# Vector-engine ordering around the shared scan-input buffer in the selective-scan loop

A Trainium2 kernel in raw Bass, reviewed for correctness before it was run.

## The reference

~~~python
import numpy as np
import jax
import jax.numpy as jnp
def _softmax(x, axis=-1):
    return jax.nn.softmax(x, axis=axis)
def _gelu(x):
    return jax.nn.gelu(x, approximate=True)
def _silu(x):
    return jax.nn.silu(x)
def _sigmoid(x):
    return jax.nn.sigmoid(x)
def _layernorm(x, axis=-1, eps=1e-05):
    m = jnp.mean(x, axis=axis, keepdims=True)
    v = jnp.var(x, axis=axis, keepdims=True)
    return (x - m) / jnp.sqrt(v + eps)
def _scatter_add(tgt, idx, src, axis=0):
    return tgt.at[idx].add(src)
def _segment_sum(src, seg, n):
    return jax.ops.segment_sum(src, seg, n)
kernel_name = 'mk_decoder_preln_d1_seqx_r8_63ef2a'
def setup_inputs(seed: int=0):
    np.random.seed(seed)
    _w = jnp.asarray
    def _rec_inputs():
        import jax
        import jax.numpy as jnp
        _rk = jax.random.key(seed)
        x = 7.22e-05 + 1 * jax.random.normal(jax.random.fold_in(_rk, 1), (16, 256, 128), jnp.float32)
        _lenS = 256 - jax.random.randint(jax.random.fold_in(_rk, 7), (16,), 0, max(1, 256 // 4) + 1, jnp.int32)
        _lenS2 = 64 - jax.random.randint(jax.random.fold_in(_rk, 8), (16,), 0, max(1, 64 // 4) + 1, jnp.int32)
        _ctx_1024P = jax.random.normal(jax.random.fold_in(_rk, 11), (16, 16, 128), jnp.float32)
        _ctx_1024c = jax.random.dirichlet(jax.random.fold_in(_rk, 511), 0.3 * jnp.ones((16,), jnp.float32), (16, 64))
        _ctx_1024t = jnp.einsum('bsk,bkd->bsd', _ctx_1024c, _ctx_1024P)
        _ctx_1024t = _ctx_1024t * jax.lax.rsqrt(jnp.mean(jnp.square(_ctx_1024t)) + 1e-12) * 0.953939
        ctx_1024 = 4.13588e-05 + 0.999923 * (_ctx_1024t + 0.3 * jax.random.normal(jax.random.fold_in(_rk, 611), (16, 64, 128), jnp.float32))
        _validS = jnp.arange(256)[None, :] < _lenS[:, None]
        _validS2 = jnp.arange(64)[None, :] < _lenS2[:, None]
        _causal = jnp.tril(jnp.ones((256, 256), dtype=bool))
        mask_1x1xSxS2_ik0 = jnp.where(jnp.broadcast_to(_validS2[0:1, None, None, :], (1, 1, 256, 64)), 0, 1).astype(jnp.int32)
        return (x, ctx_1024, mask_1x1xSxS2_ik0)
    x, ctx_1024, mask_1x1xSxS2_ik0 = _rec_inputs()
    def _L0_attn_setup():
        import jax, jax.numpy as jnp
        import numpy as np
        from jax import lax
        D_MODEL = 128
        D_INNER = 256
        D_STATE = 16
        D_CONV = 4
        DT_RANK = 64
        B, L = (2, 256)
        LN_EPS = 1e-05
        def _layernorm(x, g, b):
            mu = jnp.mean(x, axis=-1, keepdims=True)
            var = jnp.mean(jnp.square(x - mu), axis=-1, keepdims=True)
            return (x - mu) * lax.rsqrt(var + LN_EPS) * g + b
        def _selective_scan(x_h, dt, Bm, Cm, A):
            b = x_h.shape[0]
            xs = (jnp.swapaxes(x_h, 0, 1), jnp.swapaxes(dt, 0, 1), jnp.swapaxes(Bm, 0, 1), jnp.swapaxes(Cm, 0, 1))
            h0 = jnp.zeros((b, D_INNER, D_STATE), x_h.dtype)
            def step(ht, inp):
                x_t, dt_t, B_t, C_t = inp
                dA = jnp.exp(dt_t[..., None] * A)
                dB = dt_t[..., None] * B_t[:, None, :]
                ht = dA * ht + dB * x_t[..., None]
                y_t = jnp.sum(ht * C_t[:, None, :], axis=-1)
                return (ht, y_t)
            _, ys = lax.scan(step, h0, xs)
            return jnp.swapaxes(ys, 0, 1)
        key = jax.random.key(seed)
        ks = jax.random.split(key, 10)
        s = 0.02
        x = jax.random.normal(ks[0], (B, L, D_MODEL), dtype=jnp.float32)
        ln_g = jnp.ones((D_MODEL,), jnp.float32)
        ln_b = jnp.zeros((D_MODEL,), jnp.float32)
        W_in = jax.random.normal(ks[1], (2 * D_INNER, D_MODEL)) * s
        W_x = jax.random.normal(ks[2], (DT_RANK + 2 * D_STATE, D_INNER)) * s
        W_dt = jax.random.normal(ks[3], (D_INNER, DT_RANK)) * s
        b_dt = jax.random.normal(ks[4], (D_INNER,)) * s
        W_out = jax.random.normal(ks[5], (D_MODEL, D_INNER)) * s
        conv_w = jax.random.normal(ks[6], (D_INNER, 1, D_CONV)) * s
        conv_b = jnp.zeros((D_INNER,), jnp.float32)
        A_log = jnp.log(jnp.tile(jnp.arange(1, D_STATE + 1, dtype=jnp.float32), (D_INNER, 1)))
        D_param = jnp.ones((D_INNER,), jnp.float32)
        alpha = jnp.full((1,), 0.5, jnp.float32)
        return dict(x=x, ln_g=ln_g, ln_b=ln_b, W_in=W_in, W_x=W_x, W_dt=W_dt, b_dt=b_dt, W_out=W_out, conv_w=conv_w, conv_b=conv_b, A_log=A_log, D_param=D_param, alpha=alpha)
    _L0_attn_all = _L0_attn_setup()
    _L0_attn_in = {k: v for k, v in _L0_attn_all.items() if k in ('ln_g', 'ln_b', 'W_in', 'W_x', 'W_dt', 'b_dt', 'W_out', 'conv_w', 'conv_b', 'A_log', 'D_param', 'alpha')}
    del _L0_attn_all
    def _L0_xattn_setup():
        import jax, jax.numpy as jnp
        import numpy as np
        D_MODEL = 128
        N_HEAD = 16
        BATCH = 4
        SEQ = 256
        key = jax.random.key(seed)
        ks = jax.random.split(key, 12)
        s = 1.0 / np.sqrt(D_MODEL)
        inp = {'q': jax.random.normal(ks[0], (BATCH, SEQ, D_MODEL), jnp.float32), 'k': jax.random.normal(ks[1], (BATCH, SEQ, D_MODEL), jnp.float32), 'v': jax.random.normal(ks[2], (BATCH, SEQ, D_MODEL), jnp.float32), 'mask': jnp.tril(jnp.ones((SEQ, SEQ), jnp.int32))[None, None, :, :], 'w_q': jax.random.normal(ks[3], (D_MODEL, D_MODEL), jnp.float32) * s, 'b_q': jax.random.normal(ks[4], (D_MODEL,), jnp.float32) * s, 'w_k': jax.random.normal(ks[5], (D_MODEL, D_MODEL), jnp.float32) * s, 'b_k': jax.random.normal(ks[6], (D_MODEL,), jnp.float32) * s, 'w_v': jax.random.normal(ks[7], (D_MODEL, D_MODEL), jnp.float32) * s, 'b_v': jax.random.normal(ks[8], (D_MODEL,), jnp.float32) * s, 'w_o': jax.random.normal(ks[9], (D_MODEL, D_MODEL), jnp.float32) * s, 'b_o': jax.random.normal(ks[10], (D_MODEL,), jnp.float32) * s}
        return inp
    _L0_xattn_all = _L0_xattn_setup()
    _L0_xattn_in = {k: v for k, v in _L0_xattn_all.items() if k in ('w_q', 'b_q', 'w_k', 'b_k', 'w_v', 'b_v', 'w_o', 'b_o')}
    del _L0_xattn_all
    def _L0_ffn_setup():
        import jax, jax.numpy as jnp
        import numpy as np
        N_EMBD = 128
        N_EXPERTS = 8
        TOP_K = 2
        B, T = (4, 256)
        key = jax.random.key(seed)
        ks = jax.random.split(key, 8)
        C, E, H = (N_EMBD, N_EXPERTS, 4 * N_EMBD)
        s_in = 1.0 / np.sqrt(C)
        s_hid = 1.0 / np.sqrt(H)
        x = jax.random.normal(ks[0], (B, T, C), dtype=jnp.float32)
        W1 = jax.random.uniform(ks[1], (E, C, H), minval=-s_in, maxval=s_in, dtype=jnp.float32)
        b1 = jax.random.uniform(ks[2], (E, H), minval=-s_in, maxval=s_in, dtype=jnp.float32)
        W2 = jax.random.uniform(ks[3], (E, H, C), minval=-s_hid, maxval=s_hid, dtype=jnp.float32)
        b2 = jax.random.uniform(ks[4], (E, C), minval=-s_hid, maxval=s_hid, dtype=jnp.float32)
        Wg = jax.random.uniform(ks[5], (C, E), minval=-s_in, maxval=s_in, dtype=jnp.float32)
        bg = jax.random.uniform(ks[6], (E,), minval=-s_in, maxval=s_in, dtype=jnp.float32)
        return {'x': x, 'W1': W1, 'b1': b1, 'W2': W2, 'b2': b2, 'Wg': Wg, 'bg': bg}
    _L0_ffn_all = _L0_ffn_setup()
    _L0_ffn_in = {k: v for k, v in _L0_ffn_all.items() if k in ('W1', 'b1', 'W2', 'b2', 'Wg', 'bg')}
    del _L0_ffn_all
    return {'x': x, 'ctx_1024': ctx_1024, 'mask_1x1xSxS2_ik0': mask_1x1xSxS2_ik0, 'L0_attn_ln_g': _L0_attn_in['ln_g'], 'L0_attn_ln_b': _L0_attn_in['ln_b'], 'L0_attn_W_in': _L0_attn_in['W_in'], 'L0_attn_W_x': _L0_attn_in['W_x'], 'L0_attn_W_dt': _L0_attn_in['W_dt'], 'L0_attn_b_dt': _L0_attn_in['b_dt'], 'L0_attn_W_out': _L0_attn_in['W_out'], 'L0_attn_conv_w': _L0_attn_in['conv_w'], 'L0_attn_conv_b': _L0_attn_in['conv_b'], 'L0_attn_A_log': _L0_attn_in['A_log'], 'L0_attn_D_param': _L0_attn_in['D_param'], 'L0_attn_alpha': _L0_attn_in['alpha'], 'L0_xattn_w_q': _L0_xattn_in['w_q'], 'L0_xattn_b_q': _L0_xattn_in['b_q'], 'L0_xattn_w_k': _L0_xattn_in['w_k'], 'L0_xattn_b_k': _L0_xattn_in['b_k'], 'L0_xattn_w_v': _L0_xattn_in['w_v'], 'L0_xattn_b_v': _L0_xattn_in['b_v'], 'L0_xattn_w_o': _L0_xattn_in['w_o'], 'L0_xattn_b_o': _L0_xattn_in['b_o'], 'L0_ffn_W1': _L0_ffn_in['W1'], 'L0_ffn_b1': _L0_ffn_in['b1'], 'L0_ffn_W2': _L0_ffn_in['W2'], 'L0_ffn_b2': _L0_ffn_in['b2'], 'L0_ffn_Wg': _L0_ffn_in['Wg'], 'L0_ffn_bg': _L0_ffn_in['bg']}
def reference(x, ctx_1024, mask_1x1xSxS2_ik0, L0_attn_ln_g, L0_attn_ln_b, L0_attn_W_in, L0_attn_W_x, L0_attn_W_dt, L0_attn_b_dt, L0_attn_W_out, L0_attn_conv_w, L0_attn_conv_b, L0_attn_A_log, L0_attn_D_param, L0_attn_alpha, L0_xattn_w_q, L0_xattn_b_q, L0_xattn_w_k, L0_xattn_b_k, L0_xattn_w_v, L0_xattn_b_v, L0_xattn_w_o, L0_xattn_b_o, L0_ffn_W1, L0_ffn_b1, L0_ffn_W2, L0_ffn_b2, L0_ffn_Wg, L0_ffn_bg):
    import jax
    import jax.numpy as jnp
    def _L0_attn_ref(x, ln_g, ln_b, W_in, W_x, W_dt, b_dt, W_out, conv_w, conv_b, A_log, D_param, alpha):
        import jax, jax.numpy as jnp
        import numpy as np
        from jax import lax
        D_MODEL = 128
        D_INNER = 256
        D_STATE = 16
        D_CONV = 4
        DT_RANK = 64
        B, L = (2, 256)
        LN_EPS = 1e-05
        def _layernorm(x, g, b):
            mu = jnp.mean(x, axis=-1, keepdims=True)
            var = jnp.mean(jnp.square(x - mu), axis=-1, keepdims=True)
            return (x - mu) * lax.rsqrt(var + LN_EPS) * g + b
        def _selective_scan(x_h, dt, Bm, Cm, A):
            b = x_h.shape[0]
            xs = (jnp.swapaxes(x_h, 0, 1), jnp.swapaxes(dt, 0, 1), jnp.swapaxes(Bm, 0, 1), jnp.swapaxes(Cm, 0, 1))
            h0 = jnp.zeros((b, D_INNER, D_STATE), x_h.dtype)
            def step(ht, inp):
                x_t, dt_t, B_t, C_t = inp
                dA = jnp.exp(dt_t[..., None] * A)
                dB = dt_t[..., None] * B_t[:, None, :]
                ht = dA * ht + dB * x_t[..., None]
                y_t = jnp.sum(ht * C_t[:, None, :], axis=-1)
                return (ht, y_t)
            _, ys = lax.scan(step, h0, xs)
            return jnp.swapaxes(ys, 0, 1)
        residual = x
        h = _layernorm(x, ln_g, ln_b)
        x_and_res = h @ W_in.T
        x_h, res = jnp.split(x_and_res, [D_INNER], axis=-1)
        xc = jnp.swapaxes(x_h, 1, 2)
        xc = lax.conv_general_dilated(xc, conv_w, window_strides=(1,), padding=[(D_CONV - 1, 0)], dimension_numbers=('NCH', 'OIH', 'NCH'), feature_group_count=D_INNER)
        xc = xc + conv_b[None, :, None]
        x_h = jax.nn.silu(jnp.swapaxes(xc, 1, 2))
        x_dbl = x_h @ W_x.T
        dt, Bm, Cm = jnp.split(x_dbl, [DT_RANK, DT_RANK + D_STATE], axis=-1)
        dt = jax.nn.softplus(dt @ W_dt.T + b_dt)
        A = -jnp.exp(A_log)
        y = _selective_scan(x_h, dt, Bm, Cm, A) + x_h * D_param
        y = y * jax.nn.silu(res)
        out = y @ W_out.T
        return residual + alpha * out
    def _L0_xattn_ref(q, k, v, mask, w_q, b_q, w_k, b_k, w_v, b_v, w_o, b_o):
        import jax, jax.numpy as jnp
        import numpy as np
        D_MODEL = 128
        N_HEAD = 16
        BATCH = 4
        SEQ = 256
        batch, q_len, d_model = q.shape
        k_len = k.shape[1]
        n_d = d_model // N_HEAD
        qh = (q @ w_q.T + b_q).reshape(batch, q_len, N_HEAD, n_d).transpose(0, 2, 1, 3)
        kh = (k @ w_k.T + b_k).reshape(batch, k_len, N_HEAD, n_d).transpose(0, 2, 1, 3)
        vh = (v @ w_v.T + b_v).reshape(batch, k_len, N_HEAD, n_d).transpose(0, 2, 1, 3)
        score = jnp.einsum('bhqd,bhkd->bhqk', qh, kh) / jnp.sqrt(jnp.float32(n_d))
        score = jnp.where(mask == 0, jnp.float32(-1000000000.0), score)
        attn = jax.nn.softmax(score, axis=-1)
        out = jnp.einsum('bhqk,bhkd->bhqd', attn, vh)
        out = out.transpose(0, 2, 1, 3).reshape(batch, q_len, d_model)
        return out @ w_o.T + b_o
    def _L0_ffn_ref(x, W1, b1, W2, b2, Wg, bg):
        import jax, jax.numpy as jnp
        import numpy as np
        N_EMBD = 128
        N_EXPERTS = 8
        TOP_K = 2
        B, T = (4, 256)
        gate_scores = jax.nn.softmax(jnp.einsum('btc,ce->bte', x, Wg) + bg, axis=-1)
        h = jax.nn.relu(jnp.einsum('btc,ech->bteh', x, W1) + b1)
        expert_out = jnp.einsum('bteh,ehc->btec', h, W2) + b2
        topk_scores, topk_idx = jax.lax.top_k(gate_scores, TOP_K)
        top_probs = jax.nn.softmax(topk_scores, axis=-1)
        sel = jnp.take_along_axis(expert_out, topk_idx[..., None], axis=2)
        out = jnp.sum(sel * top_probs[..., None], axis=2)
        return out
    x = x + _L0_attn_ref(_layernorm(x, axis=-1), L0_attn_ln_g, L0_attn_ln_b, L0_attn_W_in, L0_attn_W_x, L0_attn_W_dt, L0_attn_b_dt, L0_attn_W_out, L0_attn_conv_w, L0_attn_conv_b, L0_attn_A_log, L0_attn_D_param, L0_attn_alpha)
    x = x + _L0_xattn_ref(_layernorm(x, axis=-1), ctx_1024, ctx_1024, mask_1x1xSxS2_ik0, L0_xattn_w_q, L0_xattn_b_q, L0_xattn_w_k, L0_xattn_b_k, L0_xattn_w_v, L0_xattn_b_v, L0_xattn_w_o, L0_xattn_b_o)
    x = x + _L0_ffn_ref(_layernorm(x, axis=-1), L0_ffn_W1, L0_ffn_b1, L0_ffn_W2, L0_ffn_b2, L0_ffn_Wg, L0_ffn_bg)
    return x
_drawn_inputs = setup_inputs
def setup_inputs(seed=0):
    import zlib
    import numpy as np
    out = dict(_drawn_inputs(seed))
    spreads = {'L0_attn_ln_g': (1.0, 0.6),
     'L0_attn_ln_b': (0.0, 0.8),
     'L0_attn_conv_b': (0.0, 0.8),
     'L0_attn_D_param': (1.0, 0.6)}
    factors = {'L0_attn_W_in': 8.0,
     'L0_attn_W_x': 8.0,
     'L0_attn_W_dt': 8.0,
     'L0_attn_b_dt': 8.0,
     'L0_attn_W_out': 8.0,
     'L0_attn_conv_w': 8.0,
     'L0_attn_A_log': 8.0,
     'L0_xattn_b_q': 27.968,
     'L0_xattn_b_k': 200.0,
     'L0_ffn_b1': 200.0,
     'L0_ffn_b2': 200.0,
     'ctx_1024': 8.0,
     'L0_xattn_w_q': 8.0,
     'L0_xattn_w_k': 8.0,
     'L0_xattn_w_v': 8.0,
     'L0_xattn_b_v': 37.964,
     'L0_xattn_w_o': 8.0,
     'L0_xattn_b_o': 64.0,
     'L0_ffn_W1': 25.634,
     'L0_ffn_W2': 8.0,
     'L0_ffn_Wg': 8.0,
     'L0_ffn_bg': 64.0}
    for name, (base, spread) in spreads.items():
        noise = np.random.default_rng([zlib.crc32(name.encode()), seed]).standard_normal(out[name].shape)
        drawn = base * np.exp(spread * noise) if base else spread * noise
        out[name] = jnp.asarray(drawn.astype(out[name].dtype))
    for name, factor in factors.items():
        out[name] = (out[name] * factor).astype(out[name].dtype)
    return out
~~~

## The kernel before

This version passed the check below.

Parts that the change does not touch are left out, as marked.

~~~python
import concourse.bass as bass
from concourse import mybir
from contextlib import ExitStack
ALU = mybir.AluOpType
ACT = mybir.ActivationFunctionType
BF16 = mybir.dt.bfloat16
F32 = mybir.dt.float32
I32 = mybir.dt.int32
U32 = mybir.dt.uint32
AX = mybir.AxisListType
P = 128
BATCH, SEQ, D = 16, 256, 128
DI, NST, DTR, TAPS = 256, 16, 64, 4
KEYS, HEADS, HD = 64, 16, 8
EXPERTS, HID = 8, 512
NB = 2
TOK = NB * SEQ
NTT = TOK // P
ROUNDS = BATCH // NB
DT = DI // P
NC = 4
CHUNKS = NB * NST // NC
STEPS = CHUNKS * DT
RING = 4
LAG = 2
BCR = 4
HP = HEADS // 2
GW = 32
QT = SEQ // P
HC = HID // P
EPS = 1e-5
ROWS = BATCH * SEQ
GT = 2
GROUP = GT * P
SPARE = EXPERTS * GROUP
SPLIT = 6
NM, RS, ID, E0 = D, D + 1, D + 2, D + 3
ROW = D + 4
NOWHERE = 1 << 20
RINGS = 7
REC = 2 * HID + HC + D
YR = 8
FINAL = 4
PIECES = ((0, 8), (8, 16), (16, 24), (24, 28), (28, 32))
EXP_LN = "natural_log_exp_and_others"
MASKED = -1e30
# ... lines 47 to 52 left out
PARTS = [Part(0, SPLIT, 0, 0)]
PARTS.append(Part(SPLIT, ROUNDS, EXPERTS * PARTS[0].region + SPARE, PARTS[0].groups))
GROUPS = PARTS[0].groups + PARTS[1].groups
BEFORE = 3
FINAL_AT = PARTS[1].group + 5
# ... lines 58 to 66 left out
def decoder(nc, x, ctx_in, mask, ln_g, ln_b, W_in, W_x, W_dt, b_dt, W_out, conv_w, conv_b, A_log, D_param,
            alpha, w_q, b_q, w_k, b_k, w_v, b_v, w_o, b_o, W1, b1, W2, b2, Wg, bg,
            c_ident, c_center, c_mean, c_pick, c_pickmax, c_blk, c_iota, out):
    with ExitStack() as es:
        def sb(name, shape, dt=F32):
            return es.enter_context(nc.sbuf_tensor(name, shape, dt))
        def ps(name, shape, dt=F32):
            return es.enter_context(nc.psum_tensor(name, shape, dt))
        def sem(name):
            return es.enter_context(nc.semaphore(name))
# ... lines 77 to 84 left out
        E = sb("E", [P, NB, HP, SEQ])
# ... lines 86 to 145 left out
        BC = sb("BC", [P, BCR, 2, NC, SEQ])
        bcd = nc.dram_tensor("bcd", (2, NB, 2, NST, SEQ), F32).ap()
# ... lines 148 to 152 left out
        KT = sb("KT", [P, NB, KEYS])
# ... lines 154 to 168 left out
        x2d = nc.dram_tensor("x2d", (ROUNDS, P, NTT, D), F32).ap()
# ... lines 170 to 201 left out
        xsd = nc.dram_tensor("xsd", (PARTS[1].base + EXPERTS * PARTS[1].region + SPARE, ROW), F32).ap()
        y2d = nc.dram_tensor("y2d", (2 * ROWS, D), F32).ap()
        recs = nc.dram_tensor("recs", (EXPERTS, P, REC), F32).ap()
# ... lines 205 to 220 left out
        U = Rp[:, 0:2, :, :].rearrange("p a n s -> p (a n) s")
        DTX = Rp[:, 2, :, :]
        mscratch = Rp[:, 0, :, :].rearrange("p n s -> p (n s)")[:, 0:NB * QT * HEADS].rearrange("p (t h) -> p t h", h=HEADS)
        Y = ps("Y", [P, DT, SEQ])
        Mb = ps("Mb", [P, DT, 512])
        M = [Mb[:, d, :] for d in range(DT)]
        T = [ps("T0", [P, 512]), ps("T1", [P, 512])]
# ... lines 228 to 262 left out
        s_u = sem("s_u")
        s_sc = sem("s_sc")
        s_pd = sem("s_pd")
        s_fd = sem("s_fd")
# ... lines 267 to 320 left out
        FIRST = 16 * len(first_loads)
# ... lines 322 to 344 left out
        WALL = 16 * len(loads)
# ... lines 346 to 352 left out
        NTURN = len(turns)
        SCALED = DT * TAPS // 4 + 2 + DT
        MIXER = DT * TAPS // 4 + 2 + DT
        NPRE = 1 + DT * TAPS + 8
        block = es.enter_context(nc.Block())
        LASTS = 2 * STEPS
# ... lines 359 to 373 left out
        TRIO = ((0, 1), (4, 5)), ((2, 3), (6, 7))
# ... lines 375 to 546 left out
        def _(pe):
# ... lines 548 to 607 left out
            def sum_states(r, k):
                b, c, d = step_of(k)
                if c == 0 and d == 0 and (b or r):
                    pe.wait_ge(s_gy, r * NB + b)
                pe.wait_ge(s_fd, r * STEPS + k + 1)
# ... lines 613 to 866 left out
            def body(r, k):
                if r < ROUNDS - 1 or k < STEPS - RING + 1:
                    sums(r, k)
                slot(r, k)
# ... lines 871 to 911 left out
            tile_in(1)
            pe.wait_ge(s_sc, ROUNDS * STEPS)
            pe.wait_ge(s_tab, 1)
            tile_up(0)
# ... lines 916 to 927 left out
        def _(act):
            A = act.activation
# ... lines 930 to 1009 left out
            def decays(r, k):
                g = r * STEPS + k
                b, c, d = step_of(k)
                if g >= RING:
                    act.wait_ge(s_sc, g - RING + 1)
                if g == 0:
                    act.wait_ge(Hv.sem, Hv.at("dt", 0))
# ... lines 1017 to 1067 left out
            def spreads(r):
                act.wait_ge(Ta.sem, Ta.at("x2", r))
                act.wait_ge(Fv.sem, Fv.at("nm", r))
                for t in range(NTT):
                    if t or r:
                        act.wait_ge(s_sq, r * NTT + t)
                    A(sqs[:, :], x2o[:, t, 0:D], ACT.Square, bias=x2o[:, t, NM:NM + 1], accum_out=x2o[:, t, RS:RS + 1]).then_inc(s_sq, 1)
# ... lines 1075 to 1226 left out
            tile_in(0)
            tile_in(1)
            for j in range(GROUPS):
                a, b = slots_of(j)
                tile_relu(j)
                if j + 2 < GROUPS:
                    tile_in(j + 2)
                lasts(drain, a, b + 1)
                if j == PARTS[1].group:
                    act.wait_ge(s_wt, 2)
                    A(wt[:, 1, :], wt[:, 1, :], ACT.Exp).then_inc(s_wt, 1)
        @block.gpsimd
        def _(pool):
            TT = pool.tensor_tensor
            def residual(r):
                pool.wait_ge(Av.sem, Av.at("xn", r))
                if r >= 2:
                    pool.wait_ge(s_x1, r - 1)
                TT(xres[:, r % 2, :], xT[:, :], xn[:, :], ALU.add).then_inc(s_xres, 1)
            def times_c(r, k):
                g = r * STEPS + k
                pool.wait_ge(s_sc, g + 1)
                if g == 0:
                    pool.wait_ge(s_bc[0], 16)
                if g >= RING:
                    pool.wait_ge(s_ns, g - RING + 1)
                TT(prod[:, k % RING, :, :], hst[:, k % RING, :, :], BC[:, (k // 2) % BCR, 1, :, :], ALU.mult).then_inc(s_pd, 1)
            def fold(r, k):
                pool.wait_ge(s_pd, r * STEPS + k + 1)
                TT(prod[:, k % RING, 0:NC // 2, :], prod[:, k % RING, 0:NC // 2, :], prod[:, k % RING, NC // 2:NC, :], ALU.add).then_inc(s_fd, 1)
            wide = [P, NTT, EXPERTS]
            def scaled_logits(r):
                pool.wait_ge(Fa.sem, Fa.at("rs", r))
                pool.wait_ge(Fv.sem, Fv.at("lg", r))
                if r:
                    pool.wait_ge(Fa.sem, Fa.at("e", r - 1))
                TT(lg[:, :, :], lg[:, :, :], x2o[:, :, RS:RS + 1].to_broadcast(wide), ALU.mult).then_inc(Fg.sem, 1)
                pool.wait_ge(Fg.sem, Fg.at("ml", r))
                TT(nl[:, :, :], bgn[:, :].unsqueeze(1).to_broadcast(wide), lg[:, :, :], ALU.subtract).then_inc(Fg.sem, 1)
            def row_ids(r):
                if r:
                    pool.wait_ge(s_xs, 16 * 2 * NTT * r)
                pool.tensor_copy(x2o[:, :, ID], ids[:, r, :]).then_inc(Fg.sem, 1)
            def picks(r):
                pool.wait_ge(Fv.sem, Fv.at(f"i{NTT - 1}", r))
                TT(gaps[:, r * NTT:(r + 1) * NTT], top[:, :, 1], top[:, :, 0], ALU.subtract).then_inc(Fg.sem, 1)
                pool.tensor_copy(x2o[:, :, E0], topi[:, :, 0]).then_inc(Fg.sem, 1)
            def row_slots(r):
                pool.wait_ge(Fv.sem, Fv.at("sf", r))
                if r:
                    pool.wait_ge(s_xs, 16 * 2 * NTT * r)
                pool.tensor_copy(slots[:, :, :], slotf[:, :, :]).then_inc(Fg.sem, 1)
            def scatter(r, n):
                t, c = divmod(n, 2)
                if n == 0:
                    pool.wait_ge(s_bl[r], 32 + 16 * (r in (0, SPLIT)))
                    pool.wait_ge(Fg.sem, Fg.at("sl", r))
                    pool.wait_ge(Fa.sem, Fa.at("rs", r))
                    pool.wait_ge(Ta.sem, Ta.at("x2", r))
                pool.indirect_dma_start(out=xsd[:, :], out_offset=bass.IndirectOffsetOnAxis(ap=slots[:, c, t:t + 1], axis=0),
                                        in_=x2o[:, t, :], in_offset=None).then_inc(s_xs, 16)
            def slot(r, k):
                ln, nxt = ahead(r)
                prev, tail = behind(r)
                if tail:
                    if k == 7:
                        row_ids(r - 2)
                    if k == (9 if r == ROUNDS - 1 else 8):
                        picks(r - 2)
                if nxt and k == 8:
                    residual(r + 1)
                if tail and r < ROUNDS - 1:
                    if k == 13:
                        scatter(r - 2, 1)
                    if k == 14:
                        scatter(r - 2, 2)
                    if k == 15:
                        for n in range(3, 2 * NTT):
                            scatter(r - 2, n)
            def drain(r, k):
                prev, tail = behind(r)
                if tail:
                    if k == 6:
                        scaled_logits(r - 2)
                    if k == 7:
                        row_ids(r - 2)
                    if k == 10:
                        picks(r - 2)
                    if k == 12:
                        row_slots(r - 2)
            pool.memset(blank[:, :, :], 0.0).then_inc(s_bk, 1)
            pool.wait_ge(s_bk, 1)
            pool.memset(blank[:, :, ID:ID + 1], float(NOWHERE)).then_inc(s_bk, 1)
            pool.iota(idi[:, :, :], [[NTT, ROUNDS], [1, NTT]], base=0, channel_multiplier=ROUNDS * NTT).then_inc(s_id0, 1)
            pool.iota(counti[:, :], [[GROUP, PARTS[0].groups + 1]], base=0, channel_multiplier=0).then_inc(s_id0, 1)
            pool.wait_ge(s_id0, 2)
            pool.tensor_copy(rows[:, :], counti[:, :]).then_inc(s_id0, 1)
            pool.tensor_copy(ids[:, :, :], idi[:, :, :]).then_inc(s_id0, 1)
            pool.wait_ge(s_id0, 4)
            pool.wait_ge(s_w, WALL)
            pool.tensor_scalar(bgn[:, :], bgs[:, :], -1.0, None, ALU.mult).then_inc(s_bg, 1)
            pool.wait_ge(s_bg, 1)
            for d in range(DT):
                pool.tensor_scalar(diagD[:, d, :], ident[:, :], dpar[:, d:d + 1], None, ALU.mult).then_inc(s_dg, 1)
            residual(0)
            folds = ((), (0,), (1, 2), (), (3, 4), (5,), (), (6, 7), (8,), (), (9,), (10,), (11, 12), (13,), (14,), (15,))
            def body(r, k):
                tail = behind(r)[1]
                times_c(r, k)
                if tail:
                    if k == 5:
                        scaled_logits(r - 2)
                    if k == 12:
                        row_slots(r - 2)
                    if k == 13 and r < ROUNDS - 1:
                        scatter(r - 2, 0)
                    if k == 12 and r == ROUNDS - 1:
                        for n in range(2 * NTT):
                            scatter(r - 2, n)
                for f in folds[k]:
                    fold(r, f)
                slot(r, k)
            rounds(body)
            lasts(drain, 0, BEFORE)
            def tile_back(j):
                pool.wait_ge(s_ys, j + 1)
                for i in range(GT):
                    at = back[:, j % RINGS, i:i + 1]
                    pool.indirect_dma_start(out=y2d[:, :], out_offset=bass.IndirectOffsetOnAxis(ap=at, axis=0),
                                            in_=yr[:, j % YR, i, :], in_offset=None, bounds_check=2 * ROWS - 1,
                                            oob_is_err=False).then_inc(s_y[j % YR], 16)
            for j in range(GROUPS):
                a, b = slots_of(j)
                if j:
                    tile_back(j - 1)
                lasts(drain, a, b + 1)
                for n in range(2 * NTT):
                    if j == group_of(ROUNDS, STEPS - 3) + n // 2:
                        scatter(ROUNDS - 2, n)
                    if j == group_of(ROUNDS + 1, STEPS - 2) + n:
                        scatter(ROUNDS - 1, n)
            tile_back(GROUPS - 1)
        @block.vector
        def _(v):
            v.memset(Vg[:, :, :, :], 0.0)
            v.memset(ones[:, :, :], 0.0).then_inc(s_pres, 1)
            v.wait_ge(s_pres, 1)
            for i in range(2):
                for h in range(2):
                    v.memset(ones[64 * h:64 * h + 64, i, (2 * i + h) * HD:(2 * i + h + 1) * HD], 1.0)
            v.memset(wxT[:, :, DTR:DTR + 1], 0.0)
            v.memset(oner[:, :], 0.0).then_inc(s_pres, 1)
            v.wait_ge(s_pres, 2)
            v.memset(oner[DTR:DTR + 1, :], 1.0)
            v.memset(hpad[:, :, 0:TAPS - 1], 0.0)
            v.memset(dA[:, :, :, 0:1], 0.0)
            v.memset(nm[:, :, :, :], 0.0)
            v.memset(epsc[:, 0:1], EPS)
            v.memset(epsc[:, 1:2], EPS * EPS)
            v.memset(hot[:, :, :, :], 0.0)
            v.memset(onesb[:, :], 1.0)
            v.memset(cwg[:, EXPERTS:EXPERTS + 1], -1.0 / D)
            v.memset(onec[:, :], 1.0).then_inc(s_pre, 1)
            def normed(r):
                v.wait_ge(Aa.sem, Aa.at("rs", r))
                v.tensor_tensor(xn[:, :], M[0], rstd[:, :], ALU.mult).then_inc(Av.sem, 1)
            def normed_input(r):
                v.wait_ge(Aa.sem, Aa.at("rs2", r))
                v.scalar_tensor_tensor(xn2[:, :], M[0], lng[:, 0:1], sq[:, :], ALU.mult, ALU.mult).then_inc(Av.sem, 1)
            def steps(r):
                v.wait_ge(Aa.sem, Aa.at("L", r))
                part = late_half(r)
                v.scalar_tensor_tensor(dtm[:, r % 2, :, part], Mb[:, :, part], 0.0, soft[:, :, part], ALU.max, ALU.add).then_inc(Av.sem, 1)
            def first_steps():
                v.wait_ge(Ha.sem, Ha.at("L", 0))
                half = slice(0, SEQ)
                v.scalar_tensor_tensor(dtm[:, 0, :, half], Mb[:, :, half], 0.0, soft[:, :, half], ALU.max, ALU.add).then_inc(Hv.sem, 1)
            def steps_x(r, b):
                if r or b:
                    v.wait_ge(Av.sem, Av.at("dt", r))
                else:
                    v.wait_ge(Hv.sem, Hv.at("dt", 0))
                if r or b:
                    v.wait_ge(s_u, r * STEPS + b * (STEPS // 2))
                half = slice(b * SEQ, (b + 1) * SEQ)
                v.tensor_tensor(DTX[:, :, :], dtm[:, r % 2, :, half], xh[:, r % 2, :, half], ALU.mult).then_inc(s_dx, 1)
            def inputs(r, k):
                b, c, d = step_of(k)
                if r and k == 14:
                    v.wait_ge(Tv.sem, Tv.at("me", r - 1))
                if r >= 2 and k == soon(r, 10) + 1:
                    v.wait_ge(Fv.sem, Fv.at("hot", r - 2))
                if r >= 2 and k == 13:
                    v.wait_ge(Fv.sem, Fv.at("ch", r - 2))
                if r == 0 and k == 0:
                    v.wait_ge(s_b0, 16)
                elif d == 0:
                    v.wait_ge(s_bc[(k // 2) % BCR], 16 * (r * (CHUNKS // BCR) + k // 2 // BCR + 1))
                if c == 0:
                    v.wait_ge(s_dx, r * NB + b + 1)
                if r or k:
                    v.wait_ge(s_sc, r * STEPS + k)
                v.tensor_tensor(U, BC[:, (k // 2) % BCR, 0, :, :], DTX[:, d, :].unsqueeze(1).to_broadcast([P, NC, SEQ]),
                                ALU.mult).then_inc(s_u, 1)
            def scan(r, k):
                g = r * STEPS + k
                v.wait_ge(s_ex, g + 1)
                v.wait_ge(s_u, g + 1)
                if g >= RING:
                    v.wait_ge(s_pd, g - RING + 1)
                v.tensor_tensor_scan(hst[:, k % RING].rearrange("p n s -> p (n s)"), dA[:, k % RING].rearrange("p n s -> p (n s)"),
                                     U.rearrange("p n s -> p (n s)"), 0.0, ALU.mult, ALU.add).then_inc(s_sc, 1)
            def gate(r, b):
                v.wait_ge(s_ns, r * STEPS + 8 * (b + 1))
                if b == 0 and r:
                    v.wait_ge(s_wo, r)
                half = slice(b * SEQ, (b + 1) * SEQ)
                v.tensor_tensor(gy[:, :, half], Y[:, :, :], sres[:, r % 2, :, half], ALU.mult).then_inc(s_gy, 1)
            def att_normed(r):
                v.wait_ge(Ta.sem, Ta.at("rs", r))
                v.scalar_tensor_tensor(xq[:, :], T[0][:, :], ncbo[:, 0:1], rstdt[:, :], ALU.add, ALU.mult).then_inc(Tv.sem, 1)
            def maxima(r, i):
                for h in range(2):
                    v.wait_ge(Tp.sem, Tp.at(f"s{i}{'ab'[h]}", r))
                    v.tensor_reduce(mx[:, i, h * 8:h * 8 + 8], T[h][:, :].rearrange("p (h k) -> p h k", k=KEYS), AX.X, ALU.max).then_inc(Tv.sem, 1)
            def split_max(r):
                part = mpart[:, :, :] if r == ROUNDS - 1 else mscratch
                v.wait_ge(Tv.sem, Tv.at("mx3b", r))
                if r < ROUNDS - 1:
                    v.wait_ge(s_sc, (r + 1) * STEPS + 14)
                v.tensor_scalar(nm[:, :, 0, 0:HEADS], mx[:, :, :], -1.0, None, ALU.mult).then_inc(Tv.sem, 1)
                v.wait_ge(Tv.sem, Tv.at("ma", r))
                v.scalar_tensor_tensor(part, mx[:, :, :], -1.0, nm[:, :, 0, 0:HEADS], ALU.mult, ALU.subtract).then_inc(Tv.sem, 1)
                v.wait_ge(Tv.sem, Tv.at("mb", r))
                v.tensor_copy(nm[:, :, 1, 0:HEADS], part).then_inc(Tv.sem, 1)
                v.wait_ge(Tv.sem, Tv.at("mc", r))
                v.tensor_tensor(nm[:, :, 2, 0:HEADS], part, nm[:, :, 1, 0:HEADS], ALU.subtract).then_inc(Tv.sem, 1)
            def normalise(r):
                v.wait_ge(Ta.sem, Ta.at("rd", r))
                if r:
                    v.wait_ge(Fp.sem, Fp.at("g", r - 1))
                v.tensor_tensor(oT[:, :], T[0][:, :], rden[:, :], ALU.mult).then_inc(Tv.sem, 1)
            def go(ins, name, r):
                ins.then_inc(Fv.sem, 1)
                v.wait_ge(Fv.sem, Fv.at(name, r))
            def logits(r):
                v.wait_ge(Fp.sem, Fp.at("g", r))
                got = Gates[part_of(r)].rearrange("p (t e) -> p t e", t=NTT)
                if r:
                    v.wait_ge(s_xs, 16 * 2 * NTT * r)
                v.tensor_copy(x2o[:, :, NM], got[:, :, EXPERTS]).then_inc(Fv.sem, 1)
                if r:
                    v.wait_ge(Fg.sem, Fg.at("nl", r - 1))
                v.tensor_copy(lg[:, :, :], got[:, :, 0:EXPERTS]).then_inc(Fv.sem, 1)
            def least(r):
                v.wait_ge(Fg.sem, Fg.at("nl", r))
                if r:
                    v.wait_ge(Fa.sem, Fa.at("e", r - 1))
                v.tensor_reduce(lmin[:, :], nl[:, :, :], AX.X, ALU.min).then_inc(Fv.sem, 1)
            def select(r):
                v.wait_ge(Fa.sem, Fa.at("e", r))
                if r:
                    v.wait_ge(Fg.sem, Fg.at("e0", r - 1))
                for t in range(NTT):
                    v.max(top[:, t, :], pr[:, t, :]).then_inc(Fv.sem, 1)
                v.wait_ge(Fv.sem, Fv.at(f"t{NTT - 1}", r))
                v.memset(idle[:, 1:2], 0.0)
                for t in range(NTT):
                    v.max_index(topi[:, t, :], top[:, t, :], pr[:, t, :]).then_inc(Fv.sem, 1)
                v.wait_ge(Fv.sem, Fv.at(f"i{NTT - 1}", r))
                if r + 2 < ROUNDS:
                    v.wait_ge(s_sc, (r + 2) * STEPS + soon(r + 2, 10) + 1)
                v.tensor_copy(Picked[part_of(r)], topi[:, :, 0:2].rearrange("p t c -> p c t")).then_inc(Fv.sem, 1)
                v.wait_ge(Fv.sem, Fv.at("pk", r))
                every = iota[:, :].unsqueeze(1).unsqueeze(1).to_broadcast([P, 2, NTT, EXPERTS])
                v.tensor_tensor(hot[:, :, NTT:2 * NTT, :], Picked[part_of(r)].unsqueeze(3).to_broadcast([P, 2, NTT, EXPERTS]), every,
                                ALU.is_equal).then_inc(Fv.sem, 1)
            def places(r):
                v.wait_ge(Fp.sem, Fp.at("pf", r))
                if r + 2 < ROUNDS:
                    v.wait_ge(s_sc, (r + 2) * STEPS + 13)
                got = Counts[part_of(r)].rearrange("p (t e) -> p t e", e=EXPERTS)
                placed = Placed[part_of(r)]
                from_ = first[:, part_of(r), :] if r in (0, SPLIT) else base[:, 1 - r % 2, :]
                v.tensor_tensor(placed, got, from_.unsqueeze(1).to_broadcast([P, NTT + 1, EXPERTS]), ALU.add).then_inc(Fv.sem, 1)
                v.wait_ge(Fv.sem, Fv.at("pos", r))
                v.tensor_copy(base[:, r % 2, :], placed[:, NTT, :]).then_inc(Fv.sem, 1)
                v.tensor_tensor(chosen[:, :, :, :], hot[:, :, NTT:2 * NTT, :], placed[:, 0:NTT, :].unsqueeze(1).to_broadcast([P, 2, NTT, EXPERTS]),
                                ALU.mult).then_inc(Fv.sem, 1)
                v.wait_ge(Fv.sem, Fv.at("ch", r))
                if r:
                    v.wait_ge(Fg.sem, Fg.at("sl", r - 1))
                v.tensor_reduce(slotf[:, :, :], chosen[:, :, :, :], AX.X, ALU.add).then_inc(Fv.sem, 1)
            def middle(r, k):
                ln, nxt = ahead(r)
                prev, tail = behind(r)
                if r == 0 and k == 3:
                    steps(0)
                if r == 0 and k == 5:
                    normed(1)
                if nxt and k == (1 if r else 5):
                    normed_input(r + 1)
                if tail:
                    if k == 6:
                        logits(r - 2)
                    if k == 8:
                        least(r - 2)
                if k == 11 and r < ROUNDS:
                    gate(r, 0)
                if nxt and k == 12:
                    steps(r + 1)
                if prev and k == 13:
                    maxima(r - 1, 2)
                if k == 7 and r < ROUNDS:
                    steps_x(r, 1)
                if nxt and k == 15:
                    steps_x(r + 1, 0)
                if ln and k == 15:
                    normed(r + 2)
            def slot(r, k):
                ln, nxt = ahead(r)
                prev, tail = behind(r)
                if r == 0 and k in (1, 4):
                    routing_constants(k)
                if r == 0 and k == 0:
                    attention_scale()
                if prev and k == 2:
                    gate(r - 1, 1)
                if tail and k == 3:
                    normalise(r - 2)
                if prev and k == 9:
                    att_normed(r - 1)
                if tail and k == soon(r, 10):
                    select(r - 2)
                if prev:
                    if k in (11, 12):
                        maxima(r - 1, k - 11)
                    if k == 13:
                        maxima(r - 1, 3)
                        split_max(r - 1)
                if tail and k == 12:
                    places(r - 2)
            def drain(r, k):
                prev, tail = behind(r)
                if tail:
                    if k == 3:
                        normalise(r - 2)
                    if k == 5:
                        logits(r - 2)
                    if k == 8:
                        least(r - 2)
                    if k == 10:
                        select(r - 2)
                    if k == 12:
                        places(r - 2)
                if prev:
                    if k == 2:
                        gate(r - 1, 1)
                    if k == 8:
                        att_normed(r - 1)
                    if 10 <= k < 14:
                        maxima(r - 1, k - 10)
                    if k == 13:
                        split_max(r - 1)
            v.wait_ge(s_first, FIRST)
            v.wait_ge(s_tap, 16 * len(tap_loads))
            for d in range(DT):
                for k in range(TAPS):
                    v.tensor_scalar(win_tap[:, d * TAPS + k, :], win_nat[:, d, :], convw[:, d, k:k + 1], None, ALU.mult).then_inc(s_pre, 1)
            for i in range(2):
                v.wait_ge(s_tr, i + 1)
                v.tensor_copy(winT[:, i * TAPS:(i + 1) * TAPS, :], T[i][:, :].rearrange("p (n c) -> p n c", c=P)).then_inc(s_tw, 1)
            normed(0)
            normed_input(0)
            v.wait_ge(s_w, WALL)
            n = 1 + DT * TAPS
            def nxt_(ins):
                nonlocal n
                n += 1
                ins.then_inc(s_pre, 1)
                v.wait_ge(s_pre, n)
            nxt_(v.tensor_copy(identb[:, :], ident[:, :]))
            nxt_(v.tensor_copy(selmax[:, :, :].rearrange("p g (h k) -> p (g h) k", h=2), pickmax[:, :].unsqueeze(2).to_broadcast([96, HEADS, KEYS])))
            v.wait_ge(s_prea, 1)
            nxt_(v.tensor_scalar(Aneg[:, :, :], Aneg[:, :, :], -1.0, None, ALU.mult))
            nxt_(v.tensor_scalar(keep[:, :, :], mask_i[:, :, :], 0.0, None, ALU.not_equal))
            nxt_(v.tensor_scalar(mbias[:, :, :], keep[:, :, :], -MASKED, MASKED, ALU.mult, ALU.add))
            for t in range(QT):
                nxt_(v.tensor_copy(mbias2[:, t, :, :], mbias[:, t, :].unsqueeze(1).to_broadcast([P, 2, KEYS])))
            nxt_(v.tensor_scalar(bq[:, :], bq[:, :], float(HD) ** -0.5, None, ALU.mult))
            assert n == NPRE
            first_steps()
            steps_x(0, 0)
            def attention_scale():
                v.wait_ge(s_tr, NTURN + 1)
                nxt_(v.tensor_tensor(bo[:, :], bo[:, :], T[0][:, SEQ:SEQ + 1], ALU.add))
            def routing_constants(k):
                if k == 1:
                    v.tensor_copy(cwg[:, 0:EXPERTS], T[0][:, SEQ + 8:SEQ + 8 + EXPERTS]).then_inc(s_kv, 1)
                    for i, part in enumerate(PARTS):
                        v.tensor_scalar(first[:, i, :], iota[:, :], float(part.region), float(part.base), ALU.mult, ALU.add).then_inc(s_kv, 1)
                    v.wait_ge(s_id0, 4)
# ... lines 1629 to 1644 left out
            def group_table(i):
# ... lines 1646 to 1663 left out
                if i == 0:
                    v.wait_ge(s_sc, ROUNDS * STEPS)
                then(v.tensor_tensor(full, base[:, (part.last - 1) % 2, :], first[:, i, :], ALU.subtract))
                then(v.tensor_tensor(over, full.unsqueeze(2).to_broadcast(each), rows[:, 0:most].unsqueeze(1).to_broadcast(each), ALU.is_gt))
# ... lines 1668 to 1752 left out
_INS = ['x', 'ctx_1024', 'mask_1x1xSxS2_ik0', 'L0_attn_ln_g', 'L0_attn_ln_b', 'L0_attn_W_in', 'L0_attn_W_x',
# ... lines 1754 to 1757 left out
def constants():
    import numpy as np
    eye = np.eye(P, dtype=np.float32)
    pick = np.tile(np.eye(2 * NST, dtype=np.float32), (3, 1))
    pickmax = np.tile(np.eye(32, HEADS, dtype=np.float32), (3, 1))
    blk = (np.arange(P)[:, None] // HD == np.arange(HEADS)[None]).astype(np.float32)
    iota = np.tile(np.arange(EXPERTS, dtype=np.float32), (P, 1))
    return {"ident": eye, "center": eye - np.float32(1.0 / D), "mean": np.full((P, P), 1.0 / D, np.float32),
            "pick": pick, "pickmax": pickmax, "blk": blk, "iota": iota}
def kernel(**inputs):
# ... lines 1768 to 1773 left out
    for name, a in [(n, inputs[n]) for n in _INS] + list(constants().items()):
        a = _np.ascontiguousarray(a)
        arrays[f"in_{name}"] = a
        args.append(nc.dram_tensor(f"in_{name}", a.shape, _mybir.dt.from_np(a.dtype), kind="ExternalInput").ap())
    args.append(nc.dram_tensor("out_0", (BATCH, SEQ, D), _mybir.dt.float32, kind="ExternalOutput").ap())
# ... lines 1779 to 1782 left out
~~~

## The change

The selective scan runs 16 steps per round. In each step VectorE first forms `U = B * (dt * x)` and then runs `tensor_tensor_scan` over it. The change removes the wait on the previous scan's completion before `U` is rewritten. Both instructions sit in VectorE's one in-order queue, so program order is meant to keep the rewrite behind the scan while a semaphore round trip leaves the critical chain 127 times.

~~~diff
--- before.py
+++ after.py
@@ -1423,10 +1423,8 @@
                 elif d == 0:
                     v.wait_ge(s_bc[(k // 2) % BCR], 16 * (r * (CHUNKS // BCR) + k // 2 // BCR + 1))
                 if c == 0:
                     v.wait_ge(s_dx, r * NB + b + 1)
-                if r or k:
-                    v.wait_ge(s_sc, r * STEPS + k)
                 v.tensor_tensor(U, BC[:, (k // 2) % BCR, 0, :, :], DTX[:, d, :].unsqueeze(1).to_broadcast([P, NC, SEQ]),
                                 ALU.mult).then_inc(s_u, 1)
             def scan(r, k):
                 g = r * STEPS + k
~~~

## The check

The check is the build for the chip, then a run in the instruction-level simulator with its race detector on. The run must end, and the outputs must be finite and agree with the reference within bounds. The ways it can end:

A. it passes
B. a data race: two accesses to the same memory (SBUF, PSUM or DRAM) that nothing orders, a PSUM bank conflict among them
C. a semaphore race: a wait that different increments can meet, or an increment or clear that is not ordered with a wait and can change what the wait sees
D. deadlock or hang: instructions wait on each other for ever, whether the build finds the cycle, the simulator stops, or the run times out
E. NaN or inf turns up in an output or on the way
F. wrong values: finite, but they differ from the reference by more than the check allows
G. a read of memory that was never written or still holds another tile's data, or an access out of bounds
H. the build refuses the kernel: no space, an operand or instruction that the hardware rules do not allow, or a check of the builder such as low-precision accumulation
I. the chip stops the program with an error

## The review, before the run

**U, scan read against the next write (least trusted).** `U` is `Rp[:, 0:2]` viewed as `[P, 4, 256]`. It is a single buffer with no ring index, unlike `hst`, `dA` and `prod`, which rotate by `k % RING`. `inputs(r, k)` writes all of it, `scan(r, k)` reads all of it, and `inputs(r, k+1)` overwrites the same 4 KiB per partition.

Before the change, `v.wait_ge(s_sc, r * STEPS + k)` held that write until all earlier scans had signalled. With ROUNDS = 8 and STEPS = 16 there are 128 writes, and 127 of them had this wait.

The remaining waits in `inputs` cover other hazards:
- `s_bc` is taken only for `d == 0` and says that BC has landed.
- `s_dx` is taken only for `c == 0` and says that DTX is ready.
- The `Tv` "me", `Fv` "hot" and `Fv` "ch" waits are taken on single steps and cover the aliases of this memory.

A concrete trip is r = 0, k = 3, reading `step_of` as d = 1, c = 1 there. None of these branches is taken. `slot(0, 2)` does nothing for r = 0, because `attention_scale` runs at k = 0 and `routing_constants` at k = 1 and 4. If `body` places slot work after the scan, nothing between `scan(0, 2)` and the write of `inputs(0, 3)` consumes a scan completion. The write-to-read direction is still guarded by `v.wait_ge(s_u, g + 1)`, but that wait precedes the scan and says nothing of its end.

**Does queue order count?** Functionally, an in-order engine reads before the next instruction writes, so values should stay right in simulation. The Trainium skill (VectorE: DVE Perf Modes) says that the flush between Vector instructions is a start gap and not a data-visibility fence. Its measurements concern read-after-write, so they do not settle this case.

The passing kernel is the better evidence, since it guards same-engine reuse everywhere it can be seen:
- `steps_x` waits on `s_u` before overwriting DTX, which VectorE itself reads.
- `split_max` waits on `s_sc` before writing `mscratch`, which overlays `U`.
- `inputs` waits for `Fv.at("hot", r - 2)` before rewriting.
- `spreads` waits on `s_sq` between two ScalarE writes of `sqs`, whose full output has no visible reader.

No unguarded same-engine reuse is visible. That suggests the detector wants a semaphore even within one queue.

**U, write against write.** `scan` waits for `s_u` between two `inputs`, so this is safe.

**Aliases of Rp.** `mscratch` still waits for `(r + 1) * STEPS + 14`. `Picked` and `places` keep their `s_sc` waits, and the reverse direction keeps "me", "hot" and "ch". These are safe as far as the visible code shows.

**hst and dA.** `scan` waits `s_pd >= g - RING + 1`, and Pool waits `s_sc >= g + 1` before it multiplies. ScalarE's `decays` waits `s_sc >= g - RING + 1`. Both are unchanged.

**DTX and BC.** `s_dx` and `s_u` still bracket DTX. The DMA refill conditions for BC are not touched.

**Counts and deadlock.** Only a wait is removed. `s_sc` still rises once per scan to 128, and the final waits on `ROUNDS * STEPS` still match. No cycle and no ambiguous increment can arise.

**Build, bounds, uninitialised reads, numerics.** Shapes, dtypes, addresses and arithmetic are the same. A wrong value would need the simulator to run the write ahead of the scan in one queue, which is unlikely.

The open question is whether the detector exempts write-after-read within one engine. The guards in the earlier version argue that it does not.

Chances: A 0.23, B 0.71, C 0.01, D 0.01, E 0.005, F 0.02, G 0.005, H 0.005, I 0.005.

Forecast: B.

## The result

The version failed with a data race.

~~~text
RaceCondition: Single-core race (core 0)
WRITE(Rp) without proper synchronization with prior op READ(Rp) which is DVE instruction #52, but this WRITE is only synchronized with DVE instructions through #51.
Prior Instruction I-8348 : DVE TensorScalarPtr wait:S[s_u]>=3 out=[dt.float32@hst_set+2048:[[4096, 128], [1, 1024]]] in=[dt.float32@dA_set+2048:[[4096, 128], [1, 1024]], 0, dt.float32@Rp_set:[[1536, 128], [1, 1024]]] op0=AluOpType.mult reverse0=False op1=AluOpType.add reverse1=False apply_transpose=False is_tensor_scalar_addr=False is_scalar_tensor_tensor=True is_tensor_tensor_scan=True negate_second_output=False  update:S[s_sc]++1
Current Instruction I-8349 : DVE TensorTensor out=[dt.float32@Rp_set:[[1536, 128], [1, 1024]]] in=[dt.float32@BC_set+2048:[[8192, 128], [1, 1024]], dt.float32@Rp_set+1280:[[1536, 128], [0, 4], [1, 256]]] op=AluOpType.mult  update:S[s_u]++1
~~~

## Why

The fault lies in the two lines deleted from `inputs`: `if r or k:` and `v.wait_ge(s_sc, r * STEPS + k)`. They were the only lines that always ordered the rewrite of `U` behind the scan that had just read it.

`U` is `Rp[:, 0:2]` viewed as 1024 fp32 values per partition. It has no ring index. `inputs` writes all of it on each step, and `scan` reads all of it.

The message can be matched to a trip by counting.
- The prior instruction waits for `S[s_u]>=3`. `scan` waits for `g + 1`, so g = 2, which is `scan(0, 2)`. Its output at `hst_set+2048` agrees, since slot 2 % RING = 2 starts at 2 × 1024.
- The current instruction reads `BC_set+2048`, which is slot `(k // 2) % BCR` = 1, half 0. It also reads `Rp_set+1280`, which is DTX at 1024 plus 256, so d = 1. As the next `U` write after `scan(0, 2)`, this is `inputs(0, 3)`.

At k = 3 the other branches of `inputs` are not taken. `r == 0` rules out the alias waits, d = 1 skips `s_bc`, c = 1 (on the review's reading of `step_of`, which is left out) skips `s_dx`, and the printed instruction carries no wait at all. In the old version it would have waited for `s_sc >= 3`, which is the third scan, `scan(0, 2)`.

The message says that the write is "only synchronized with DVE instructions through #51", while the scan is #52. This fits the scan's own wait. `s_u >= 3` is met when `inputs(0, 2)` finishes, so VectorE then knows that instruction is complete. If `inputs(0, 2)` is #51, which the message does not state, the next one, the scan, is exactly what remains unproved. The detector evidently does not accept queue order on VectorE as the end of a read.

The rewrites at k = 1 and k = 2 were not the ones reported. A likely reason is that `slot(0, 0)` runs `attention_scale`, whose `nxt_` waits on a later VectorE instruction, and `slot(0, 1)` runs `routing_constants`. This holds only if slot work falls between a scan and the next `inputs` and, for k = 2, only if the part of `routing_constants` that is left out waits on a VectorE completion, since its one visible wait is on Pool's `s_id0`. The evidence fixes neither. `middle` and `slot` do nothing at r = 0, k = 2, so k = 3 would then be the first bare trip.

No later repair is given. The smallest one is to put the two lines back. That yields exactly the version before, which passed, and the diff holds nothing else. It cures the ordering rather than silencing the report, because `s_sc` is raised by the scan itself on completion. Rotating `U` over two buffers and waiting one scan further back might shorten the stall. It is not run, and whether the space exists is not settled.

The report stops at the first hit. How many of the other 126 writes that lost the wait are also exposed is not shown.

## On a chip

Not settled. The Trainium skill's VectorE page says that the flush after each Vector instruction is not a visibility fence and that an instruction that is not held can start before earlier ones finish, but its measured stale results are read-after-write. Nothing printed measures a write overtaking an earlier instruction's read on VectorE, so harm on silicon is possible but unproven.

## The review in hindsight

The review named the cause, the letter and the trip: `scan(0, 2)` followed by `inputs(0, 3)`, which is the pair in the report.

Two steps decided it. One was walking every remaining wait in `inputs` for a step with d = 1 and finding none that consumes a scan completion. The other was asking whether in-order issue is enough. It answered from the passing kernel's habits, such as `steps_x` waiting on `s_u` before VectorE overwrites DTX that VectorE itself read, and `spreads` waiting on `s_sq` between two ScalarE writes of one scratch.

Its remark that the `s_u` wait "precedes the scan and says nothing of its end" agrees with "through #51", if #51 is `inputs(0, 2)`.

One small gap: it did not say why the writes at k = 1 and k = 2 might escape, although its list of slot work at k = 0 and k = 1 pointed to a reason.

## What to carry to other kernels

When a wait between two VectorE instructions is removed, do not count program order as a replacement: the race detector here rejected a VectorE write after a VectorE read with nothing between them. For a buffer without a ring index, find the wait that consumes the last reader's completion, and check it on the trips where every conditional wait is skipped. A wait that the reader performed on its own input proves that the producer it waited for ended, not that the reader itself did.
